# A change to a kernel

A Trainium2 kernel in raw Bass. Each change is traced through the code before it is run; then its result is given, and at the end why.

## The inputs

From the reference program:

~~~python
kernel_name = 'mk_xattn_seq_d4_seqx_r4_0947b1'
~~~

The reference program's inputs, by name, type and shape:

~~~text
x: float32 [4, 512, 256]
ctx_1024: float32 [4, 512, 256]
mask_BxSxS_ik0: int32 [4, 512, 512]
mask_BxSxS2_if1: int32 [4, 512, 512]
mask_BxSxS2_ik0: int32 [4, 512, 512]
L0_xattn_Wq1: float32 [16, 256, 16]
L0_xattn_Wk1: float32 [16, 256, 16]
L0_xattn_Wv1: float32 [16, 256, 16]
L0_xattn_Wq2: float32 [16, 256, 16]
L0_xattn_Wk2: float32 [16, 256, 16]
L0_xattn_Wv2: float32 [16, 256, 16]
L0_xattn_ln1_g: float32 [256]
L0_xattn_ln1_b: float32 [256]
L0_xattn_ln2_g: float32 [256]
L0_xattn_ln2_b: float32 [256]
L0_xattn_ln3_g: float32 [256]
L0_xattn_ln3_b: float32 [256]
L0_xattn_fc1_w: float32 [256, 256]
L0_xattn_fc1_b: float32 [256]
L0_xattn_fc2_w: float32 [256, 256]
L0_xattn_fc2_b: float32 [256]
L1_xattn_norm1_w: float32 [256]
L1_xattn_norm2_w: float32 [256]
L1_xattn_norm3_w: float32 [256]
L1_xattn_sa_wq: float32 [256, 256]
L1_xattn_sa_wk: float32 [256, 256]
L1_xattn_sa_wv: float32 [256, 256]
L1_xattn_sa_wo: float32 [256, 256]
L1_xattn_ca_wq: float32 [256, 256]
L1_xattn_ca_wk: float32 [256, 256]
L1_xattn_ca_wv: float32 [256, 256]
L1_xattn_ca_wo: float32 [256, 256]
L1_xattn_gate_w: float32 [8, 256]
L1_xattn_exp_w1: float32 [8, 1024, 256]
L1_xattn_exp_w2: float32 [8, 256, 1024]
L1_xattn_sh_w1: float32 [1024, 256]
L1_xattn_sh_w2: float32 [256, 1024]
L2_xattn_sa_wq: float32 [256, 256]
L2_xattn_sa_bq: float32 [256]
L2_xattn_sa_wk: float32 [256, 256]
L2_xattn_sa_bk: float32 [256]
L2_xattn_sa_wv: float32 [256, 256]
L2_xattn_sa_bv: float32 [256]
L2_xattn_sa_wo: float32 [256, 256]
L2_xattn_sa_bo: float32 [256]
L2_xattn_ca_wq: float32 [256, 256]
L2_xattn_ca_bq: float32 [256]
L2_xattn_ca_wk: float32 [256, 256]
L2_xattn_ca_bk: float32 [256]
L2_xattn_ca_wv: float32 [256, 256]
L2_xattn_ca_bv: float32 [256]
L2_xattn_ca_wo: float32 [256, 256]
L2_xattn_ca_bo: float32 [256]
L2_xattn_ff_w1: float32 [256, 1024]
L2_xattn_ff_b1: float32 [1024]
L2_xattn_ff_w2: float32 [1024, 256]
L2_xattn_ff_b2: float32 [256]
L2_xattn_ln1_g: float32 [256]
L2_xattn_ln1_b: float32 [256]
L2_xattn_ln2_g: float32 [256]
L2_xattn_ln2_b: float32 [256]
L2_xattn_ln3_g: float32 [256]
L2_xattn_ln3_b: float32 [256]
L3_xattn_Wq: float32 [256, 256]
L3_xattn_bq: float32 [256]
L3_xattn_Wk: float32 [256, 256]
L3_xattn_bk: float32 [256]
L3_xattn_Wv: float32 [256, 256]
L3_xattn_bv: float32 [256]
L3_xattn_gamma: float32 [256]
L3_xattn_beta: float32 [256]
~~~

## The kernel

This version passes the check below. Parts that the changes do not touch are left out, as marked.

~~~python
from contextlib import ExitStack
import concourse.bass as bass
from concourse import mybir
F32 = mybir.dt.float32
F32R = mybir.dt.float32r
BF16 = mybir.dt.bfloat16
I32 = mybir.dt.int32
U32 = mybir.dt.uint32
ALU = mybir.AluOpType
ACT = mybir.ActivationFunctionType
AX = mybir.AxisListType
B, S, D = 4, 512, 256
P = 128
KB = D // P
QT = S // P
NT = B * QT
E, HID = 8, 4 * D
HB = HID // P
SLOTS = 512
G = SLOTS // P
GS = 2 * G
BIG = float(2 ** 66)
WQ, WK, WV, WO, WEND = 0, 256, 512, 768, 1024
SELW = 512 + 64
PARTS = ((0, 0), (1, 0), (0, 1))
ROW_HIGH, ROW_PEN, ROW_LOW = 3, 7, 35
# ... lines 27 to 29 left out
        self.name, self.dk, self.causal, self.mask, self.length = name, dk, causal, mask, length
# ... lines 31 to 34 left out
        self.couples = self.per_group // 2
        self.halves = QT * self.couples
# ... lines 37 to 44 left out
ATT = [
# ... lines 46 to 61 left out
FEED = {"f0": Feed(D // P, masked=True), "moe": Feed(HB, E + 1), "f2": Feed(HB)}
ORDER = ["a0", "a1", "f0", "a2", "a3", "moe", "a4", "a5", "f2", "a6"]
BLOCKS = [["a0", "a1"], ["f0"], ["a2", "a3"], ["moe"], ["a4", "a5"], ["f2"], ["a6"]]
PER_TURN = 2
TURNS = E // PER_TURN
class Signal:
    def __init__(self, sem, per, unit=1, after=None):
        self.sem, self.per, self.unit, self.base = sem, per, unit, {}
# ... lines 70 to 74 left out
    def at(self, st, b, k):
        b, off = b if isinstance(b, tuple) else (b, 0)
        per = self.per.get(st, 0) * self.unit
        return b * per + (self.base[st] + off * per + k * self.unit)
class Tally:
    def __init__(self, sem, unit=1):
        self.sem, self.unit, self.count, self.value = sem, unit, 0, {}
    def mark(self, *key):
        self.count += self.unit
        self.value[key] = self.count
    def at(self, *key):
        return self.sem, self.value.get(key, 0)
# ... lines 87 to 89 left out
def timetable(a):
    h, out = a.halves, []
    step = h // 4
    for qt in range(QT):
# ... lines 94 to 101 stand in the diff
    out += [(2 * h, "cnld", 2, 0), (2 * h, "tokens", 2, 0), (2 * h + 2 * step, "norms", 2, 0),
            (2 * h + 3 * step, "kvld", 2, 0), (3 * h, "x", 2, 0), (3 * h, "x", 2, 1)]
    out += [(3 * h + step, "c", 2, 0), (3 * h + step, "c", 2, 1), (3 * h + 2 * step, "q", 2, 0),
            (3 * h + 3 * step, "k", 2, 0)]
    out += [(0, "wload", 0, 0), (1, "wscale", 0, 0), (2 * h + 3, "rawload", 0, 0)]
    return out
def wanted(work, a, st, b, first):
# ... lines 109 to 114 left out
def schedule(stages, base):
    units = [(st, b) for st in stages for b in range(B)]
    end = base + len(units)
    halves = ATT[int(stages[0][1:])].halves
    couples = halves // QT
    for j in range(4 * base - 6, 4 * end + 2):
# ... lines 121 to 124 left out
        for t, work, ahead, n in timetable(ATT[int(stages[0][1:])]):
            beside.setdefault(t, []).append((work, ahead, n))
        for h in range(halves):
            if there(j):
                yield ("ST", j, h)
            if there(j + 2):
                yield ("S", j + 2, h)
# ... lines 132 to 138 stand in the diff
                k = m + ahead
                if base <= k < end:
                    st, b = units[k - base]
                    if wanted(work, ATT[int(st[1:])], st, b, st == stages[0]):
                        yield (work, k, n)
            kb = h // couples - 1
            if h % couples == 0:
                if kb >= 0 and there(j):
# ... lines 147 to 153 stand in the diff
        return ctx.enter_context(nc.sbuf_tensor(name, shape, dt))
    def sem(name):
        return ctx.enter_context(nc.semaphore(name))
# ... lines 157 to 163 left out
    def tally(name, unit=1):
        return Tally(sem(name), unit)
# ... lines 166 to 168 left out
    wcol = sb("wcol", [P, 2, 6], F32)
# ... lines 170 to 176 left out
    identf = sb("identf", [P, P], F32)
# ... lines 178 to 196 left out
    OB = ctx.enter_context(nc.psum_tensor("outputs", [P, S], F32))
    RING = [SB[n // 2][:, n % 2, :] for n in range(4)]
    OUTS = [RB[0], RB[1], OB, RB[2]]
    c_first = sem("c_first")
    c_const = sem("c_const")
    c_x0 = sem("c_x0")
    c_x = sem("c_x")
# ... lines 204 to 209 stand in the diff
    c_rD = tally("c_rD")
    c_st = tally("c_st")
    c_exp = tally("c_exp")
# ... lines 213 to 220 stand in the diff
    c_sums = tally("c_sums")
    c_normed = tally("c_normed")
    c_cn = tally("c_cn", 16)
    c_cs = tally("c_cs")
    c_kv = tally("c_kv", 16)
    c_mask = tally("c_mask", 16)
    c_maskb = tally("c_maskb")
# ... lines 228 to 267 left out
    def wait_x(eng, st, b):
        before = ORDER[ORDER.index(st) - 1]
# ... lines 270 to 296 left out
    def centre(dve, st, b, qt):
        r = qt % 2
        dve.wait_ge(c_rstd.sem, c_rstd.at(st, b, qt + 1))
        dve.wait_ge(c_xout.sem, c_xout.at(st, b, max(qt - 1, 0)))
        dve.tensor_scalar(xh[:, r, :], y[:, r, :], mv[:, r, 0:1], rstd[:, r, :], ALU.subtract,
                          ALU.mult).then_inc(c_xh.sem, 1)
    def load_expert(sp, st, e):
        f = FEED[st]
        if f.experts == 1:
            sp.dma_start(wcolf[:, 0:f.hb], io[f"{st}col"]).then_inc(c_rawb, 16)
            sp.dma_start(wrowf[:, :, :], io[f"{st}row"]).then_inc(c_rawb, 16)
        src = io[f"{st}w"] if f.experts == 1 else io[f"{st}w"][bass.ds(e, 1), :, :].rearrange("o p n -> (o p) n")
        sp.dma_start(raw[:, 0:f.width], src).then_inc(c_raw, 16)
    def attention_block(mem, stages):
        def sb(name, shape, dt):
            return mem.enter_context(nc.sbuf_tensor(f"{name}_{stages[0]}", shape, dt))
        base = sum(B * len(s) for s in BLOCKS[:BLOCKS.index(stages)] if s[0][0] == "a")
        units = {base + n: unit for n, unit in enumerate((st, b) for st in stages for b in range(B))}
        a0 = att[stages[0]]
        heads, slot, group, couples, halves = a0.heads, a0.slot, a0.per_group, a0.couples, a0.halves
        first, last = stages[0] == ORDER[0], stages[-1] == ORDER[-1]
        length = a0.length
        masked = a0.mask is not None
        number = sum(s[0][0] == "a" for s in BLOCKS[:BLOCKS.index(stages)])
# ... lines 321 to 332 stand in the diff
        o = sb("o", [P, 2, D], F32)
        oTn = sb("oTn", [P, 2, KB, P], F32)
        rinv = sb("rinv", [P, heads, 1], F32)
# ... lines 336 to 339 left out
        if length:
            cn = sb("cn", [P, QT, D], F32)
            amax = sb("amax", [P, 2, QT], F32)
            qz = sb("qz", [P, 2, 32], F32R)
# ... lines 344 to 348 left out
        work = list(schedule(stages, base))
        ring, turns = {}, []
        for kind, j, n in work:
# ... lines 352 to 355 left out
            elif kind in RINGED:
                ring[kind, j, n] = len(turns)
                by = "D" if kind == "V" and att[units[j][0]].bias else RINGED[kind][n]
                turns.append(({"A": c_rA, "D": c_rD}[by], (kind, j, n)))
        for given, key in turns:
            c_ring.mark(*key)
            given.mark(*key)
# ... lines 363 to 369 stand in the diff
                c_exp.mark(j, n)
            if kind == "PV":
                c_pv.mark(j, n)
            if kind == "oT":
# ... lines 374 to 386 stand in the diff
                if a.length:
                    c_keep.mark(j)
                if a.kv == "mctx":
                    c_cs.mark(j)
                if a.rms:
                    c_squares.mark(j)
# ... lines 393 to 406 left out
            if kind == "ln":
# ... lines 408 to 412 left out
                if last and n == QT - 1:
                    c_out.mark(j)
            if kind == "y" and not att[units[j][0]].ln:
                x_done[(*units[j], n)] = c_rD.at("y", j, n)
        def scores_bank(j, h):
            return SB[((j - 4 * base) * halves + h) % 2]
        def halves_before(j, h, n):
            return divmod(j * halves + h - n, halves)
# ... lines 421 to 427 stand in the diff
                k = n % 2
                sp.dma_start(wt[:, k, :, :], io[f"w{n}"]).then_inc(c_w[k], 16)
                sp.dma_start(wcol[:, k, :], io[f"col{n}"]).then_inc(c_w[k], 16)
                sp.dma_start(wrow[:, k, :, :], io[f"row{n}"]).then_inc(c_w[k], 16)
            def same(src, count):
                return src.unsqueeze(1).to_broadcast([src.shape[0], count, src.shape[1]])
# ... lines 434 to 468 stand in the diff
                sp.dma_start(identf[:, :], io["identf"]).then_inc(c_first, 16)
                weights(0)
                for dst, name in ((identb, "identb"), (causal, "causal"), (iota, "iota"), (gw, "gw"),
                                  (iota8, "iota8"), (norm3, "norm3")):
# ... lines 473 to 484 stand in the diff
                if kind == "mrows":
                    minimum_rows(j)
                if kind == "kvld":
                    _, b, _, _ = stage_of(j)
                    sp.wait_ge(*c_ring.at("V", j - 1, 1))
                    sp.dma_start(kvT[:, :, :], io["ctxT"][b:b + 1, :, :, :]
                                 .rearrange("o p k n -> (o p) k n")).then_inc(c_kv.sem, 16)
                if kind == "cnld":
                    _, b, _, _ = stage_of(j)
                    sp.wait_ge(*c_ring.at("c", j - 1, 1))
                    sp.dma_start(cn[:, :, :], io["ctx"][b:b + 1, :, :]
                                 .rearrange("o (q p) d -> p (o q) d", p=P)).then_inc(c_cn.sem, 16)
                if kind == "maskld":
                    _, b, a, _ = stage_of(j)
# ... lines 499 to 501 left out
                if kind == "wload":
                    st, b, _, _ = stage_of(j)
                    before = ORDER[ORDER.index(st) - 1]
# ... lines 505 to 508 left out
                if kind == "ln" and last and n == QT - 1:
                    _, b, _, _ = stage_of(j)
# ... lines 511 to 517 left out
        def _(pool):
            def scale(n):
                a, k = ATT[n], n % 2
                wait_weights(pool, n)
                wq = wt[:, k, :, WQ:WK]
                pool.tensor_scalar(wq, wq, -a.dk ** -0.5, None, ALU.mult)
                pool.tensor_scalar(wcol[:, k, 0:KB], wcol[:, k, 0:KB], -a.dk ** -0.5, None, ALU.mult)
                pool.drain()
                pool.sem_inc(c_ready, 1)
            if first:
                for s in (c_xs, c_sq, c_rstd, c_xout):
                    pool.sem_inc(s.sem, s.start)
                for eps, column in eps_of.items():
                    pool.memset(column, eps)
# ... lines 532 to 544 stand in the diff
                    scale(int(st[1:]) + 1)
                if kind == "tokens":
                    st, b, a, _ = stage_of(j)
                    tiles = X[:, b * QT:(b + 1) * QT, :]
                    if a.rms:
                        wait_x(pool, st, b)
                        pool.wait_ge(*c_ring.at("x", j - 1, 1))
                        pool.tensor_tensor(xs[:, :, :], tiles, tiles, ALU.mult).then_inc(c_squares.sem, 1)
                    if a.kv == "mctx":
                        pool.wait_ge(*c_keep.at(j))
                        pool.wait_ge(*c_cn.at(j))
                        pool.tensor_tensor(cn[:, :, :], cn[:, :, :], keep[:, 1, b * QT:(b + 1) * QT].unsqueeze(2)
                                           .to_broadcast([P, QT, D]), ALU.mult).then_inc(c_cs.sem, 1)
                if kind == "norms":
                    st, b, a, _ = stage_of(j)
                    pool.wait_ge(*c_sums.at(j))
                    pool.tensor_tensor(rs4[:, :], ms[:, :], minus_half[:, :], ALU.pow)
                    pool.drain()
# ... lines 563 to 565 left out
                if kind == "maskcv":
                    pool.wait_ge(*c_mask.at(j))
                    pool.wait_ge(*c_rD.at("S", 4 * (j - 2) + 3, halves - 1, 1))
# ... lines 569 to 583 left out
        def _(pe):
            def bank_free(*key):
                n = ring[key]
                if n >= 3:
                    given, before = turns[n - 3]
                    pe.wait_ge(*given.at(*before))
            def key_scores(j, h):
                m, u = divmod(j, 4)
                _, _, a, _ = stage_of(m)
# ... lines 593 to 597 left out
                for e in range(2):
                    rows, g = a.place(u, 2 * p + e)
                    last = pe.matmul(scores_bank(j, h)[:, e, q0:S], K[rows, g, kb * P:(kb + 1) * P],
                                     Q[rows, g, q0:S], start=True, stop=not (a.causal or a.mask is not None))
                if not (a.causal or a.mask is not None):
                    last.then_inc(c_st.sem, 1)
            def key_penalties(j, h):
                m, u = divmod(j, 4)
                _, _, a, _ = stage_of(m)
                kb, _ = divmod(h, couples)
                q0 = a.since(kb)
                if a.mask is not None and u == 0 and h == 0:
                    pe.wait_ge(*c_rA.at("mT", m, QT - 1))
                for e in range(2):
                    out = scores_bank(j, h)[:, e, :]
                    if a.causal:
                        last = pe.matmul(out[:, q0:q0 + P], causal[:, :], identb[:, :], start=False, stop=True)
                    if a.mask is not None:
                        last = pe.matmul(out, identb[:, :], maskT[:, m % 2, kb, :], start=False, stop=True)
                if a.causal or a.mask is not None:
                    last.then_inc(c_st.sem, 1)
            def query_scores(j, n):
                m, u = divmod(j, 4)
                _, _, a, _ = stage_of(m)
# ... lines 622 to 628 stand in the diff
                    last = pe.matmul(bank("S", j, n, e)[:, 0:w], Q[rows, g, qt * P:(qt + 1) * P],
                                     K[rows, g, 0:w], start=True, stop=not a.causal)
                    if not a.causal:
                        last.then_inc(c_ring.sem, 1)
                if a.causal:
                    for e in range(2):
                        pe.matmul(bank("S", j, n, e)[:, w - P:w], identb[:, :], causal[:, :],
                                  start=False, stop=True).then_inc(c_ring.sem, 1)
            def outputs(j, kb):
                m, u = divmod(j, 4)
                _, _, a, _ = stage_of(m)
                q0 = a.since(kb)
                pe.wait_ge(*c_exp.at(j, (kb + 1) * couples - 1))
                if kb == 0:
                    pe.wait_ge(*c_oT.at(j - 1))
                    if u == 0:
                        given = c_rD if a.bias else c_rA
                        pe.wait_ge(*given.at("V", m, 1))
                for x in range(group):
                    c = (u * group + x) * slot
                    last = pe.matmul(OB[x * slot:(x + 1) * slot, q0:S], V[:, m % 2, kb, c:c + slot],
                                     probT[:, kb % 2, x, q0:S], start=(kb == 0), stop=(kb == QT - 1))
                last.then_inc(c_pv.sem, 1)
            if first:
# ... lines 653 to 660 stand in the diff
                if kind == "exp":
                    key_penalties(j, n)
                if kind == "S":
                    query_scores(j, n)
                if kind == "PV":
                    outputs(j, n)
                if kind not in RINGED:
                    continue
# ... lines 669 to 676 stand in the diff
                    if n == 0:
                        if a.rms:
                            pe.wait_ge(*c_normed.at(j))
                        else:
                            wait_x(pe, st, b)
                    for qt in range(QT):
                        src = xs[:, qt, :] if a.rms else X[:, b * QT + qt, :]
                        last = pe.transpose(out[:, qt * P:(qt + 1) * P], src[:, n * P:(n + 1) * P], identf[:, :])
                if kind == "c":
                    if n == 0:
                        pe.wait_ge(*c_cs.at(j))
                    for qt in range(QT):
                        last = pe.transpose(out[:, qt * P:(qt + 1) * P], cn[:, qt, n * P:(n + 1) * P], identf[:, :])
                if kind in ("q", "k"):
                    if n == 0 and kind == "q":
                        pe.wait_ge(c_ready, int(st[1:]) + 1)
                        pe.wait_ge(*c_rA.at("x", j, 0))
                        pe.wait_ge(*c_rD.at("x", j, 1))
                    if n == 0 and kind == "k" and a.kv == "ctx":
                        pe.wait_ge(*c_kv.at(j))
                    if n == 0 and kind == "k" and a.kv == "mctx":
                        pe.wait_ge(*c_rA.at("c", j, 0))
                        pe.wait_ge(*c_rD.at("c", j, 1))
                    src = xT if kind == "q" or a.kv == "self" else kvT
                    c0 = (WQ if kind == "q" else WK) + n * P
                    for kb in range(KB):
                        last = pe.matmul(out[:, :], wt[:, k, kb, c0:c0 + P], src[:, kb, :],
                                         start=(kb == 0), stop=(kb == KB - 1))
                if kind == "V":
                    src = xT if a.kv == "self" else kvT
                    for e in range(2):
                        t = 2 * n + e
                        for kb in range(KB):
                            last = pe.matmul(out[:, e * D:(e + 1) * D], src[:, kb, t * P:(t + 1) * P],
                                             wt[:, k, kb, WV:WO], start=(kb == 0), stop=(kb == KB - 1))
                if kind == "mT":
                    if n == 0:
                        pe.wait_ge(*c_maskb.at(j))
                    for qt in range(QT):
                        last = pe.matmul(out[:, qt * P:(qt + 1) * P], maskb[:, j % 2, qt, n * P:(n + 1) * P],
                                         identb[:, :], start=True, stop=True)
                if kind == "len":
                    pe.wait_ge(*c_qz.at(j, n))
# ... lines 720 to 726 stand in the diff
                    for g in range(G):
                        last = pe.transpose(out[:, g * P:(g + 1) * P], oT[:, g, n * P:(n + 1) * P], identf[:, :])
                if kind == "ot":
                    pe.wait_ge(*c_rD.at("on", j, n))
                    for kb in range(KB):
                        last = pe.transpose(out[:, kb * P:(kb + 1) * P], o[:, n % 2, kb * P:(kb + 1) * P],
                                            identf[:, :])
                if kind == "y":
                    pe.wait_ge(*c_rA.at("ot", j, n))
                    for kb in range(KB):
                        last = pe.matmul(out[:, 0:D], oTn[:, n % 2, kb, :], wt[:, k, kb, WO:WEND],
                                         start=(kb == 0), stop=(kb == KB - 1))
                last.then_inc(c_ring.sem, 1)
        @block.scalar
        def _(act):
# ... lines 742 to 748 stand in the diff
                    _, _, a, _ = stage_of(m)
                    kb, p = divmod(n, couples)
                    q0 = a.since(kb)
# ... lines 752 to 754 left out
                    act.activation(probT[:, kb % 2, 2 * p:2 * p + 2, q0:S], scores_bank(j, n)[:, :, q0:S], ACT.Exp,
                                   bias=0.0, scale=-1.0).then_inc(c_exp.sem, 1)
                if kind == "oT":
                    m, u = divmod(j, 4)
                    act.wait_ge(*c_pv.at(j, QT - 1))
                    if u == 0:
# ... lines 761 to 771 stand in the diff
                if kind == "x" and n == 0:
                    act.wait_ge(*c_ring.at("x", j, 0))
                    if a.rms:
                        act.wait_ge(c_ready, int(st[1:]) + 1)
                        act.activation(xT[:, 0, :], bank("x", j, 0)[:, :], ACT.Identity, bias=0.0,
                                       scale=wcol[:, k, 4:5]).then_inc(c_rA.sem, 1)
                    else:
                        act.activation(xT[:, 0, :], bank("x", j, 0)[:, :], ACT.Copy).then_inc(c_rA.sem, 1)
                if kind == "c" and n == 0:
# ... lines 781 to 796 stand in the diff
                                   bank("V", j, n)[:, :].rearrange("p (t h s) -> p t h s", t=2, s=a.dk), ACT.Copy)\
                        .then_inc(c_rA.sem, 1)
                if kind == "mT":
                    act.wait_ge(*c_ring.at("mT", j, n))
                    act.activation(maskT[:, j % 2, n, :], bank("mT", j, n)[:, :], ACT.Copy).then_inc(c_rA.sem, 1)
                if kind == "ot":
                    act.wait_ge(*c_ring.at("ot", j, n))
                    act.wait_ge(*c_ring.at("y", j, n - 2))
                    act.activation(oTn[:, n % 2, :, :].rearrange("p k n -> p (k n)"), bank("ot", j, n)[:, 0:D],
                                   ACT.Copy).then_inc(c_rA.sem, 1)
        @block.vector
# ... lines 808 to 815 stand in the diff
                    .then_inc(c_rD.sem, 1)
                dve.drain()
                dve.tensor_reduce(lens[:, 0:1], nz[:, :], AX.X, ALU.add)
                dve.drain()
                dve.reciprocal(lens[:, 1:2], lens[:, 0:1])
                dve.tensor_scalar(nz[:, :], iota[0:8, :], lens[:, 0:1], BIG, ALU.is_ge, ALU.mult)
                dve.drain()
                dve.tensor_scalar(lens[:, 2:3], lens[:, 1:2], 0.0, None, ALU.mult)
# ... lines 824 to 830 stand in the diff
                dve.drain()
                dve.bn_stats(bn[:, r, :], y[:, r, :])
                dve.drain()
                dve.bn_aggr(mv[:, r, :], bn[:, r, :]).then_inc(c_mean.sem, 1)
            if first:
                for s in (c_ss, c_var, c_xh, c_tlow, c_wlow, c_low, c_hD):
                    dve.sem_inc(s.sem, s.start)
                dve.memset(selz[:, :], 0.0)
# ... lines 839 to 848 stand in the diff
                    _, _, a, _ = stage_of(m)
                    qt, p = divmod(n, couples)
                    w = a.width(qt)
# ... lines 852 to 859 stand in the diff
                            least = dve.tensor_reduce(out, sc, AX.X, ALU.min)
                        else:
# ... lines 862 to 873 stand in the diff
                which = int(st[1:])
                if kind == "tokens" and a.length:
                    wait_x(dve, st, b)
                    dve.tensor_reduce(amax[:, which, :], X[:, b * QT:(b + 1) * QT, :], AX.X, ALU.max,
                                      apply_absolute_value=True)
                    dve.drain()
                    dve.tensor_scalar(keep[:, which, b * QT:(b + 1) * QT], amax[:, which, :], 0.0, None,
                                      ALU.is_gt).then_inc(c_keep.sem, 1)
                if kind == "norms":
                    dve.wait_ge(*c_squares.at(j))
                    dve.tensor_reduce(ss[:, :], xs[:, :, :], AX.X, ALU.add)
                    dve.drain()
                    dve.tensor_scalar(ms[:, :], ss[:, :], 1.0 / D, 1e-5, ALU.mult, ALU.add).then_inc(c_sums.sem, 1)
                if kind == "x" and n == 1:
                    dve.wait_ge(*c_ring.at("x", j, 1))
                    if a.rms:
                        dve.wait_ge(c_ready, which + 1)
                        dve.tensor_scalar(xT[:, 1, :], bank("x", j, 1)[:, :], wcol[:, k, 5:6], None,
                                          ALU.mult).then_inc(c_rD.sem, 1)
                    else:
                        dve.tensor_copy(xT[:, 1, :], bank("x", j, 1)[:, :]).then_inc(c_rD.sem, 1)
                if kind == "c" and n == 1:
                    dve.wait_ge(*c_ring.at("c", j, 1))
                    dve.tensor_copy(kvT[:, 1, :], bank("c", j, 1)[:, :]).then_inc(c_rD.sem, 1)
                if kind in ("q", "k"):
                    col = n + (KB if kind == "k" else 0)
                    if n == 0 and kind == "q":
# ... lines 901 to 910 stand in the diff
                                      bank("V", j, n)[:, :].rearrange("p (t h s) -> p t h s", t=2, s=a.dk),
                                      wrow[:, k, 0, :].rearrange("p (h s) -> p h s", s=a.dk).unsqueeze(1)
                                      .to_broadcast([P, 2, heads, a.dk]), ALU.add).then_inc(c_rD.sem, 1)
                if kind == "len":
                    lengths(j, n)
                if kind == "on":
                    view = bank("on", j, n)[:, :].rearrange("p (h s) -> p h s", s=slot)
                    dve.wait_ge(*c_ring.at("on", j, n))
                    dve.reciprocal(rinv[:, :, :], view[:, :, a.dk:a.dk + 1])
                    dve.drain()
                    if a.length:
                        dve.tensor_scalar(rinv[:, :, :], rinv[:, :, :], keep[:, which, b * QT + n:b * QT + n + 1],
                                          None, ALU.mult)
                        dve.drain()
                    if a.wo:
                        dve.wait_ge(*c_ring.at("ot", j, n - 2))
                    dve.tensor_tensor(o[:, n % 2, :].rearrange("p (h s) -> p h s", s=a.dk), view[:, :, 0:a.dk],
                                      rinv[:, :, :].to_broadcast([P, heads, a.dk]), ALU.mult).then_inc(c_rD.sem, 1)
                    if not a.wo:
                        dve.drain()
                        dve.tensor_tensor(y[:, n % 2, :], o[:, n % 2, :], tile(b, n), ALU.add)
                        moments_of(j, n)
                if kind == "y":
                    dve.wait_ge(*c_ring.at("y", j, n))
# ... lines 935 to 948 left out
    def feed_block(mem, stages):
# ... lines 950 to 952 left out
        def sb(name, shape, dt):
            return mem.enter_context(nc.sbuf_tensor(f"{name}_{st}", shape, dt))
# ... lines 955 to 977 left out
        def landed(it, more):
            before = {"f0": 0, "moe": 1, "f2": 1 + FEED["moe"].experts}[st]
            return it * (16 * PER_TURN) + 16 * (before + more + 1)
        @block.sync
        def _(sp):
# ... lines 983 to 988 left out
        def _(pool):
# ... lines 990 to 1006 left out
        def _(pe):
            def turn(it, base, experts):
                total = experts * f.blocks
                for m in range(total + f.ahead):
                    if m < total:
                        slot, unit, n = m // f.blocks, m // f.hb % QT, m % f.hb
                        bank = RING[m % 4]
# ... lines 1014 to 1016 left out
                        for kb in range(KB):
                            for a, c in PARTS:
                                last = pe.matmul(bank, w1(slot, a, kb, n), tokens[:, c, kb, unit * S:(unit + 1) * S],
# ... lines 1020 to 1023 left out
                    if i >= 0:
                        slot, unit, n = i // f.blocks, i // f.hb, i % f.hb
                        pe.wait_ge(c_low.sem, c_low.at(st, it, base + i + 1))
                        for t in range(QT):
                            if n == 0:
                                pe.wait_ge(c_hD.sem, c_hD.at(st, it, max(unit - 1, 0) * QT + (t + 1 if unit else 0)))
                            for a, c in PARTS:
                                last = pe.matmul(OUTS[t][:, 0:D], hidden[:, i % 4, a, t * P:(t + 1) * P],
# ... lines 1032 to 1035 left out
            def logits(b):
# ... lines 1037 to 1039 left out
                for t in range(b * QT, (b + 1) * QT):
                    for kb in range(KB):
                        for a in range(2):
                            last = pe.matmul(OUTS[3][:, t * 2 * E:(t + 1) * 2 * E],
# ... lines 1044 to 1268 left out
    for n, (wq, wk, wv, wo, bq, bk, bv, bo, g, be, nw) in enumerate(ws):
# ... lines 1270 to 1272 left out
    for st, w1, b1, w2, b2, g, be in (
            ("f0", v[L0 + "fc1_w"].T, v[L0 + "fc1_b"], v[L0 + "fc2_w"].T, v[L0 + "fc2_b"],
             v[L0 + "ln3_g"], v[L0 + "ln3_b"]),
            ("f2", v[L2 + "ff_w1"], v[L2 + "ff_b1"], v[L2 + "ff_w2"], v[L2 + "ff_b2"],
             v[L2 + "ln3_g"], v[L2 + "ln3_b"])):
# ... lines 1278 to 1295 left out
        which = column // dk % 4
# ... lines 1297 to 1306 left out
~~~

## The check

Each version is built for the chip and then run in the instruction-level simulator with its race detector on. The run must end, and the outputs must be finite and agree with the reference within bounds. A version can fail by a data race, a semaphore race, a deadlock, NaN or inf, wrong values, a read of memory that it has not written, or a refusal by the build. The simulator fills memory that was never written with NaN and refuses most reads of bytes that still belong to an earlier tile.

## Change 1, to the kernel above

~~~diff
--- before.py
+++ after.py
@@ -94,8 +94,8 @@
         out += [(2 + qt, "on", -1, qt), (3 + qt, "ot", -1, qt), (4 + qt, "y", -1, qt),
                 (qt + (5 if a.wo else 3), "ln", -1, qt)]
     for u in range(QT):
-        out += [(u * h + 1, "oT", 0, u - 1), (u * h + 1, "m", 0, u + 1),
-                (u * h + step, "mrows", 0, u + 1), (u * h + step, "stack", 0, u + 3)]
+        out += [(u * h + 1, "oT", 0, u - 1), (u * h, "stack", 0, u + 3),
+                (u * h, "split", 0, u + 1), (u * h + 1, "m", 0, u + 1), (u * h + 1, "mrows", 0, u + 1)]
     out += [(6, "len", 1, 0), (h + 6, "len", 1, 1), (6, "maskld", 1, 0), (10, "maskcv", 1, 0)]
     out += [(h + 1, "q", 1, 1), (h + 2 * step, "k", 1, 1), (2 * h + 1, "V", 1, 0), (2 * h + 2 * step, "V", 1, 1)]
     out += [(2 * h + n * step, "mT", 1, n) for n in range(QT)]
@@ -132,7 +132,7 @@
             if there(j):
                 yield ("exp", j, h)
             for work, ahead, n in beside.get(u * halves + h, []):
-                if work in ("oT", "stack", "m", "mrows"):
+                if work in ("oT", "stack", "split", "m", "mrows"):
                     if there(4 * m + n):
                         yield (work, 4 * m + n, 0)
                     continue
@@ -147,7 +147,7 @@
                     yield ("PV", j, kb)
                 if kb < 0 and there(j - 1):
                     yield ("PV", j - 1, QT - 1)
-RINGED = {"x": "AD", "c": "AD", "q": "DD", "k": "DD", "V": "AA", "len": "DD", "m": "DD", "on": "DDDD",
+RINGED = {"x": "AD", "c": "AD", "q": "DD", "k": "DD", "V": "AA", "len": "DD", "m": "AA", "on": "DDDD",
           "ot": "AAAA", "y": "DDDD", "mT": "AAAA"}
 def build(nc, io, ctx):
     def sb(name, shape, dt):
@@ -204,6 +204,7 @@
     c_w = [sem("c_weights0"), sem("c_weights1")]
     c_ready = sem("c_ready")
     c_blank = sem("c_blank")
+    c_fixed = sem("c_fixed")
     c_static = sem("c_static")
     c_ring = tally("c_ring")
     c_rA = tally("c_rA")
@@ -213,8 +214,8 @@
     c_pv = tally("c_pv")
     c_oT = tally("c_oT")
     c_hi = tally("c_hi")
-    c_mhi = tally("c_mhi")
-    c_stack = [tally("c_stack0", 16), tally("c_stack1", 16)]
+    c_split = tally("c_split")
+    c_stack = [tally(f"c_stack{n}", 16) for n in range(4)]
     c_mrows = [tally("c_mrows0", 16), tally("c_mrows1", 16)]
     c_keep = tally("c_keep")
     c_squares = tally("c_squares")
@@ -321,12 +322,14 @@
         xs = sb("xs", [P, QT, D], F32)
         xT = sb("xT", [P, KB, S], F32)
         kvT = sb("kvT", [P, KB, S], F32)
-        parts = sb("parts", [P, 2, KB, 2, S], F32R)
-        Q = sb("Q", [P, GS, S], F32R)
-        K = sb("K", [P, GS, S], F32R)
-        fixed = sb("fixed", [P, 2, S], F32)
-        negm = sb("negm", [P, 3, 32], F32)
-        mrow = sb("mrow", [P, 2, 2, P], F32R)
+        parts = sb("parts", [P, KB, 4, S], F32R)
+        high, low = {"q": 1, "k": 2}, {"q": 0, "k": 3}
+        stacks = sb("stacks", [P, GS, 2, S], F32R)
+        Q, K = stacks[:, :, 0, :], stacks[:, :, 1, :]
+        fixed = sb("fixed", [32, 2, S], F32)
+        negm = sb("negm", [P, 3, QT, group], F32)
+        mx = sb("mx", [P, 2, QT, 32], F32R)
+        mrow = sb("mrow", [8, 2, S], F32R)
         V = sb("V", [P, 2, QT, SLOTS], F32)
         probT = sb("probT", [P, 2, group, S], F32)
         oT = sb("oT", [P, G, S], F32)
@@ -363,7 +366,7 @@
         def bank(*key):
             return RB[ring[key] % 3]
         def stack_transfers():
-            return 15 if length else 13
+            return 9 if length else 7
         for kind, j, n in work:
             if kind == "exp":
                 c_st.mark(j, n)
@@ -374,13 +377,13 @@
                 c_oT.mark(j)
             if kind in "qk":
                 c_hi.mark(kind, j, n)
-            if kind == "m":
-                c_mhi.mark(j)
+            if kind == "split":
+                c_split.mark(j)
             if kind == "stack":
                 for _ in range(stack_transfers()):
-                    c_stack[j % 2].mark(j)
+                    c_stack[j % 4].mark(j)
             if kind == "mrows":
-                for _ in range(group):
+                for _ in range(2):
                     c_mrows[j % 2].mark(j)
             if kind == "tokens":
                 a = att[units[j][0]]
@@ -421,7 +424,6 @@
         def stage_of(m):
             st, b = units[m]
             return st, b, att[st], int(st[1:]) % 2
-        blanks = 2 * (number + 1)
         @block.sync
         def _(sp):
             def weights(n):
@@ -434,35 +436,31 @@
             def stack(j):
                 m, u = divmod(j, 4)
                 blk = u // 2
-                done = c_stack[j % 2].sem
+                done = c_stack[j % 4].sem
                 sp.wait_ge(*c_hi.at("k", m, blk))
                 sp.wait_ge(*c_rD.at("k", m, blk))
                 if j >= 4 * base + 4:
                     sp.wait_ge(*c_st.at(j - 4, halves - 1))
-                for dst, kind, order in ((Q, 0, (0, 1, 0)), (K, 1, (0, 0, 1))):
-                    for n, part in enumerate(order):
-                        for t in range(2):
-                            c = 64 * (u % 2) + 32 * t
-                            sp.dma_start(dst[n:P:4, 2 * u + t, :].bitcast(F32),
-                                         parts[c:c + 32, kind, blk, part, :].bitcast(F32)).then_inc(done, 16)
-                sp.dma_start(Q[ROW_HIGH:P:32, 2 * u:2 * u + 2, :].bitcast(F32),
+                for n, which in enumerate((slice(1, 3), slice(0, 3, 2), slice(1, 4, 2))):
+                    for t in range(2):
+                        c = 64 * (u % 2) + 32 * t
+                        sp.dma_start(stacks[n:P:4, 2 * u + t, :, :].bitcast(F32),
+                                     parts[c:c + 32, blk, which, :].bitcast(F32)).then_inc(done, 16)
+                sp.dma_start(stacks[ROW_HIGH:P:32, 2 * u:2 * u + 2, 0, :].bitcast(F32),
                              same(fixed[0:4, 0, :], 2)).then_inc(done, 16)
                 if length:
                     sp.wait_ge(*c_pen.at(m, blk))
                     for t in range(2):
                         c = 4 * (u % 2) + 2 * t
-                        sp.dma_start(K[ROW_PEN:P:64, 2 * u + t, :].bitcast(F32),
+                        sp.dma_start(stacks[ROW_PEN:P:64, 2 * u + t, 1, :].bitcast(F32),
                                      pen[c:c + 2, blk, :].bitcast(F32)).then_inc(done, 16)
             def minimum_rows(j):
                 u = j % 4
                 done = c_mrows[j % 2].sem
-                sp.wait_ge(*c_rD.at("m", j, 0))
-                sp.wait_ge(*c_mhi.at(j))
-                for part, row in ((0, ROW_HIGH), (1, ROW_LOW)):
-                    for e in range(group // 2 if group == 4 else 1):
-                        dst = Q[row + 64 * e:row + 64 * e + 1, 2 * u:2 * u + 2, :].bitcast(F32)
-                        sp.dma_start(dst.rearrange("p t (q n) -> p (t q) n", q=QT),
-                                     mrow[8 * e:8 * e + 8, j % 2, part, :].bitcast(F32)).then_inc(done, 16)
+                sp.wait_ge(*c_rA.at("m", j, 0))
+                for t in range(2):
+                    sp.dma_start(stacks[ROW_HIGH:P:32, 2 * u + t, 0, :].bitcast(F32),
+                                 mrow[4 * t:4 * t + 4, j % 2, :].bitcast(F32)).then_inc(done, 16)
             if first:
                 tokens = io["x"].rearrange("b (q p) d -> p (b q) d", p=P)
                 sp.dma_start(X[:, 0:QT, :], tokens[:, 0:QT, :]).then_inc(c_x0, 16)
@@ -473,12 +471,14 @@
                     sp.dma_start(dst[(slice(None),) * len(dst.shape)], io[name]).then_inc(c_const, 16)
                 sp.dma_start(X[:, QT:NT, :], tokens[:, QT:NT, :]).then_inc(c_x, 16)
                 weights(1)
-            sp.wait_ge(c_blank, blanks)
-            sp.dma_start(K[ROW_HIGH:P:32, :, :].bitcast(F32),
-                         same(fixed[0:4, 1, :], GS)).then_inc(c_static, 16)
-            sp.dma_start(Q[ROW_PEN:P:64, :, :].bitcast(F32),
+            sp.wait_ge(c_fixed, number + 1)
+            sp.dma_start(stacks[ROW_HIGH:P:4, :, :, :].rearrange("p g a n -> p (g a) n").bitcast(F32),
+                         same(fixed[0:32, 0, :], 2 * GS)).then_inc(c_static, 16)
+            sp.wait_ge(c_static, 48 * number + 16)
+            sp.dma_start(stacks[ROW_HIGH:P:32, :, 1, :].bitcast(F32), same(fixed[0:4, 1, :], GS)).then_inc(c_static, 16)
+            sp.dma_start(stacks[ROW_PEN:P:64, :, 0, :].bitcast(F32),
                          same(fixed[0:2, 1 if length else 0, :], GS)).then_inc(c_static, 16)
-            sp.wait_ge(c_static, 32 * (number + 1))
+            sp.wait_ge(c_static, 48 * (number + 1))
             for kind, j, n in work:
                 if kind == "stack":
                     stack(j)
@@ -532,13 +532,13 @@
                 pool.memset(minus_half[:, :], -0.5)
                 pool.drain()
             pool.memset(fixed[:, 0, :], 0.0)
-            pool.memset(fixed[:, 1, :], 1.0)
+            pool.memset(fixed[:, 1, :], 1.0).then_inc(c_fixed, 1)
+            if first:
+                scale(0)
             pool.memset(V[:, :, :, :], 0.0)
             pool.drain()
             pool.memset(V[:, :, :, :].rearrange("p n t (h s) -> p (n t h) s", s=slot)[:, :, a0.dk:a0.dk + 1], 1.0)\
                 .then_inc(c_blank, 1)
-            if first:
-                scale(0)
             for kind, j, n in work:
                 if kind == "wscale":
                     st, _, _, _ = stage_of(j)
@@ -622,7 +622,9 @@
                 qt, p = divmod(n, couples)
                 w = a.width(qt)
                 if n == 0:
-                    pe.wait_ge(*c_stack[j % 2].at(j))
+                    pe.wait_ge(*c_stack[j % 4].at(j))
+                    if j == 0:
+                        pe.wait_ge(c_const, 96)
                 for e in range(2):
                     rows, g = a.place(u, 2 * p + e)
                     bank_free("S", j, n, e)
@@ -653,8 +655,6 @@
                 for s in (c_turned, c_hid, c_h):
                     pe.sem_inc(s.sem, s.start)
                 pe.wait_ge(c_first, 16)
-                pe.wait_ge(c_const, 96)
-            pe.wait_ge(c_static, 32 * (number + 1))
             for kind, j, n in work:
                 if kind == "ST":
                     key_scores(j, n)
@@ -669,8 +669,11 @@
                 bank_free(kind, j, n)
                 out = bank(kind, j, n)
                 if kind == "m":
-                    pe.wait_ge(*c_rD.at("S", j, halves - 1, 1))
-                    pe.transpose(out[0:32, 0:P], negm[:, j % 3, :], identf[:, :]).then_inc(c_ring.sem, 1)
+                    pe.wait_ge(*c_split.at(j))
+                    for qt in range(QT):
+                        last = pe.transpose(out[0:32, qt * P:(qt + 1) * P], mx[:, j % 2, qt, :].bitcast(F32),
+                                            identf[:, :])
+                    last.then_inc(c_ring.sem, 1)
                     continue
                 st, b, a, k = stage_of(j)
                 if kind == "x":
@@ -720,7 +723,7 @@
                     pe.wait_ge(*c_hi.at("k", j, n))
                     pe.wait_ge(*c_rD.at("k", j, n))
                     for part, other in PARTS:
-                        last = pe.matmul(out[0:32, :], qz[:, part, :], parts[:, 1, n, other, :],
+                        last = pe.matmul(out[0:32, :], qz[:, part, :], parts[:, n, (high, low)[other]["k"], :],
                                          start=((part, other) == PARTS[0]), stop=((part, other) == PARTS[-1]))
                 if kind == "on":
                     pe.wait_ge(*c_oT.at(4 * j + 3))
@@ -742,7 +745,6 @@
             if first:
                 for s in (c_thigh, c_whigh, c_high):
                     act.sem_inc(s.sem, s.start)
-            act.wait_ge(c_blank, blanks)
             for kind, j, n in work:
                 if kind == "exp":
                     m, u = divmod(j, 4)
@@ -761,11 +763,9 @@
                         act.wait_ge(*c_ring.at("on", m - 1, QT - 1))
                     act.activation(oT[:, u, :], OB[:, :], ACT.Copy).then_inc(c_oT.sem, 1)
                 if kind == "m":
-                    rows = QT * group
                     act.wait_ge(*c_ring.at("m", j, 0))
                     act.wait_ge(*c_mrows[j % 2].at(j - 2))
-                    act.activation(mrow[0:rows, j % 2, 0, :], bank("m", j, 0)[0:rows, 0:P], ACT.Copy, scale=-1.0)\
-                        .then_inc(c_mhi.sem, 1)
+                    act.activation(mrow[:, j % 2, :], bank("m", j, 0)[0:8, :], ACT.Copy).then_inc(c_rA.sem, 1)
                 if kind not in ("x", "c", "q", "k", "V", "mT", "ot"):
                     continue
                 st, b, a, k = stage_of(j)
@@ -781,16 +781,18 @@
                     act.wait_ge(*c_ring.at("c", j, 0))
                     act.activation(kvT[:, 0, :], bank("c", j, 0)[:, :], ACT.Copy).then_inc(c_rA.sem, 1)
                 if kind in ("q", "k"):
-                    which, col = "qk".index(kind), n + (KB if kind == "k" else 0)
+                    col = n + (KB if kind == "k" else 0)
                     act.wait_ge(*c_ring.at(kind, j, n))
                     if n == 0 and kind == "q":
                         act.wait_ge(c_ready, int(st[1:]) + 1)
                     if j > base:
                         before = 4 * (j - 1) + 2 * n + 1
-                        act.wait_ge(*c_stack[before % 2].at(before))
-                    act.activation(parts[:, which, n, 0, :], bank(kind, j, n)[:, :], ACT.Identity,
+                        act.wait_ge(*c_stack[before % 4].at(before))
+                    act.activation(parts[:, n, high[kind], :], bank(kind, j, n)[:, :], ACT.Identity,
                                    bias=wcol[:, k, col:col + 1], scale=1.0).then_inc(c_hi.sem, 1)
                 if kind == "V" and not a.bias:
+                    if j == base and n == 0:
+                        act.wait_ge(c_blank, number + 1)
                     act.wait_ge(*c_ring.at("V", j, n))
                     act.activation(V[:, j % 2, 2 * n:2 * n + 2, :].rearrange("p t (h s) -> p t h s", s=slot)
                                    [:, :, :, 0:a.dk],
@@ -808,8 +810,10 @@
         def _(dve):
             def lengths(j, blk):
                 dve.drain()
+                if j == 0 and blk == 0:
+                    dve.wait_ge(c_const, 96)
                 dve.wait_ge(*c_hi.at("q", j, blk))
-                dve.tensor_tensor(qz[:, :, :], parts[:, 0, blk, :, 0:1].bitcast(F32).to_broadcast([P, 2, 32]),
+                dve.tensor_tensor(qz[:, :, :], parts[:, blk, 1::-1, 0:1].bitcast(F32).to_broadcast([P, 2, 32]),
                                   selz[:, :].unsqueeze(1).to_broadcast([P, 2, 32]), ALU.mult).then_inc(c_qz.sem, 1)
                 dve.wait_ge(*c_ring.at("len", j, blk))
                 dve.tensor_scalar(nz[:, :], bank("len", j, blk)[0:8, :], 0.0, None, ALU.not_equal)\
@@ -824,7 +828,7 @@
                 dve.drain()
                 if j > base:
                     before = 4 * (j - 1) + 2 * blk + 1
-                    dve.wait_ge(*c_stack[before % 2].at(before))
+                    dve.wait_ge(*c_stack[before % 4].at(before))
                 dve.tensor_scalar(pen[:, blk, :], nz[:, :], lens[:, 2:3], None, ALU.add).then_inc(c_pen.sem, 1)
             def moments_of(j, n):
                 r = n % 2
@@ -839,10 +843,7 @@
                 dve.drain()
                 dve.wait_ge(c_first, 16)
                 dve.tensor_reduce(selz[:, 0:8], identf[:, :].rearrange("p (n d) -> p n d", d=16), AX.X, ALU.add)
-                dve.wait_ge(c_const, 96)
-            dve.memset(negm[:, :, :], 0.0)
-            dve.memset(K[:, :, :].bitcast(F32), 0.0)
-            dve.memset(Q[:, :, :].bitcast(F32), 0.0).then_inc(c_blank, 1)
+            dve.memset(mx[:, :, :, :].bitcast(F32), 0.0)
             for kind, j, n in work:
                 if kind == "S":
                     m, u = divmod(j, 4)
@@ -852,8 +853,7 @@
                     if a.mask is not None and u == 0 and n == 0:
                         dve.wait_ge(*c_maskb.at(m))
                     for e in range(2):
-                        c = (e * couples + p) * QT + qt
-                        out = negm[:, j % 3, c:c + 1]
+                        out = negm[:, j % 3, qt, 2 * p + e:2 * p + e + 1]
                         sc = bank("S", j, n, e)[:, 0:w]
                         dve.wait_ge(*c_ring.at("S", j, n, e))
                         if a.mask is None:
@@ -862,12 +862,15 @@
                             least = dve.tensor_tensor_reduce(sc, sc, maskb[:, m % 2, qt, :], 1.0, BIG * 2, ALU.add,
                                                              ALU.min, out)
                         least.then_inc(c_rD.sem, 1)
-                if kind == "m":
-                    rows = QT * group
-                    dve.wait_ge(*c_mhi.at(j))
-                    dve.scalar_tensor_tensor(out=mrow[0:rows, j % 2, 1, :], in0=bank("m", j, 0)[0:rows, 0:P],
-                                             scalar=-1.0, in1=mrow[0:rows, j % 2, 0, :].bitcast(F32),
-                                             op0=ALU.mult, op1=ALU.subtract).then_inc(c_rD.sem, 1)
+                if kind == "split":
+                    apart = 8 // group
+                    dve.wait_ge(*c_ring.at("m", j - 2, 0))
+                    dve.drain()
+                    dve.tensor_scalar(mx[:, j % 2, :, 0:8:apart], negm[:, j % 3, :, :], -1.0, None, ALU.mult)
+                    dve.drain()
+                    dve.scalar_tensor_tensor(out=mx[:, j % 2, :, 1:8:apart], in0=negm[:, j % 3, :, :], scalar=-1.0,
+                                             in1=mx[:, j % 2, :, 0:8:apart].bitcast(F32), op0=ALU.mult,
+                                             op1=ALU.subtract).then_inc(c_split.sem, 1)
                 if kind not in ("tokens", "norms", "x", "c", "q", "k", "V", "len", "on", "y", "ln"):
                     continue
                 st, b, a, k = stage_of(j)
@@ -901,10 +904,12 @@
                         dve.wait_ge(c_ready, which + 1)
                     dve.wait_ge(*c_hi.at(kind, j, n))
                     dve.scalar_tensor_tensor(
-                        out=parts[:, "qk".index(kind), n, 1, :], in0=bank(kind, j, n)[:, :],
-                        scalar=wcol[:, k, col:col + 1], in1=parts[:, "qk".index(kind), n, 0, :].bitcast(F32),
+                        out=parts[:, n, low[kind], :], in0=bank(kind, j, n)[:, :],
+                        scalar=wcol[:, k, col:col + 1], in1=parts[:, n, high[kind], :].bitcast(F32),
                         op0=ALU.add, op1=ALU.subtract).then_inc(c_rD.sem, 1)
                 if kind == "V" and a.bias:
+                    if j == base and n == 0:
+                        dve.wait_ge(c_blank, number + 1)
                     dve.wait_ge(*c_ring.at("V", j, n))
                     dve.tensor_tensor(V[:, j % 2, 2 * n:2 * n + 2, :].rearrange("p t (h s) -> p t h s", s=slot)
                                       [:, :, :, 0:a.dk],
~~~

### Trace

1. The hunks in order:
 - `timetable`: "stack" moves to `u*h`; "split" is new at `u*h`; "m" and "mrows" are at `u*h+1`.
 - `schedule`: "split" joins the per-unit kinds.
 - `RINGED`: "m" goes from "DD" to "AA".
 - Semaphores: `c_fixed` and `c_split` are new, `c_mhi` is gone, `c_stack` becomes four.
 - Buffers: `parts` is reordered; `stacks` replaces the tensors Q and K; `fixed` has 32 partitions; `negm`, `mx` and `mrow` are new or reshaped.
 - Tallies: 7 or 9 transfers per stack, 2 per mrows.
 - sync: `stack`, `minimum_rows` and the static rows.
 - gpsimd: `c_fixed`, `scale(0)` earlier.
 - tensor: waits moved, four transposes for "m", `parts` index in "len".
 - scalar: "m" copy, `parts` index, `c_blank` wait moved to V.
 - vector: `lengths`, removed memsets, `negm` index, "split", `parts`, V wait.

2. Schedule. Slot j yields ST(j,0), S(j+2,0), exp(j,0), then stack(j+3) and split(j+1); at h=1 come oT(j-1), m(j+1), mrows(j+1). All halves of S(j+1) ran in slot j-1. First trip: stack(4·base) falls in slot 4·base-3, split(4·base) in slot 4·base-1. The range opens at 4·base-6, and k(base,0) is at `3h+3*step` of slot group base-2, that is slot 4·base-5, before the stack that needs it. k(m,1) at `h+2*step` precedes stack u=2 at 3h. With length, "len" at 6 and h+6 precedes stacks at h=8 and 3h=24.

3. Can the engines block each other? stack(j+3) waits `c_st.at(j-1, halves-1)`, issued in slot j-1. split(j+1) waits m(j-1). m(j+1) waits split(j+1). The scalar m waits m's ring entry and mrows(j-1). mrows(j+1) waits `c_rA`. Every wait points earlier in the one list that all engines walk, so these added waits form no cycle. oT(j-1) at h=1 needs PV(j-1,3), yielded at h=0 of slot j.

4. Ring accounting. `RINGED["m"][0]` is "A", so the mark goes to `c_rA`, and the scalar copy carries `then_inc(c_rA.sem, 1)` once per m. The vector increment left with the old block. Counts agree, and bank reuse three turns later waits on the engine that reads the bank.

5. Do rows land correctly? Old `c = (e*couples+p)*QT+qt` put head (p,e) at row 64e of group 2u+p for group 4. New: apart=2, head x=2p+e has high in column 2x and low in 2x+1; `mrow[4*t:4*t+4]` to rows 3,35,67,99 gives t=p, rows 3+64e high, 35+64e low. For group 2: apart=4, columns 0,4 high and 1,5 low; t=e, rows 3 and 35, while rows 67 and 99 receive zeros from the `mx` memset. The signs match: high = -negm, low = -negm - high.

6. Stack content. `parts` order is q-low 0, q-high 1, k-high 2, k-low 3. `slice(1,3)` gives q-high/k-high; `slice(0,3,2)` q-low/k-high; `slice(1,4,2)` q-high/k-low. These equal the old orders (0,1,0) and (0,0,1). Each transfer is [32,2,512] on both sides. Count 3·2+1=7, plus 2 with length=9, equal to `stack_transfers`.

7. Never-written bytes in `stacks`? Rows 0,1,2 mod 4 come from the stack transfers. Rows 3 mod 4 are 32 rows (3..127), zeroed for all 8·2 planes by the first static DMA. The second and third overwrite some of these rows, and `wait_ge(c_static, 48*number+16)` stands between. The Trainium skill's DMA page says two DMAs are ordered only by the completion semaphore, and that wait supplies it. All three give 48; the final wait is 48·(number+1). The removed tensor-engine static wait is carried by sync's wait, then `c_stack`, then S.

8. `fixed`: only the second memset increments `c_fixed`, without a drain. Is the first complete? The GPSIMD page has each core finish its share before its next instruction, and completion requires all cores' writes to have drained. Both memsets use the same 32 partitions, hence the same cores, so the second's completion covers the first.

9. Semaphore ambiguity: stack(j+4) adds to `c_stack[j%4]` only after c_st(j), which follows the wait for stack(j). The scalar's wait `before=4*(j-1)+2*n+1` cannot be met by stack(4j+2n+1), since that one needs k(j,n) from the scalar engine itself. The even stack's reads of `parts` are covered too: q(m+1,0) is issued after S(4m,0), which waited for stack 4m, and the ring passes that on.

10. `mx` and `negm` hazards. split(j) writes `mx[:, j%2]` after ring m(j-2). The drain precedes the read of `negm[:, j%3]`; the next write of that slot, S(j+3), follows the drains of split(j+1) on the same queue. `negm` loses its memset, yet every (qt, 2p+e) is written. Columns 8 to 31 of `mx` come from the memset, and a second drain separates high from its use in low.

11. Moved waits. `c_const` is waited before S(0,0); the causal use follows on that queue. `lengths` at j=0 has its own wait because len(0,0) falls earlier. Later vector uses follow this wait on the same queue. `c_blank` is now one increment per block, matched by number+1 before the first V write; PE reads V after that write. `scale(0)` waits for weights issued before sync's `c_fixed` wait, so no circle forms.

12. Operands. `parts[:, blk, 1::-1, 0:1]` has step -512 and count 2, giving high then low as `qz` needs. The vector page names step ±1 among the conditions for a fast mode; it does not settle how the builder slices a negative step, so a small doubt remains. Four [128,32] transposes fill a 2 KiB bank; the copy reads 8 partitions by 512. Space grows by 1 KiB for `mx`, 2 KiB for `mrow`, less some of `negm`: under 3 KiB.

13. The lines for ST's mrows wait (593-597) are left out. The printed tallies for mrows match two transfers. No step reached a failure. The riskiest new access is the mrows write into rows that S(j) read; it closes through `sp.wait_ge(*c_rA.at("m", j, 0))`, since m follows S on the tensor queue. The forecast is a pass, with doubt over the reversed slice and unseen lines.

Verdict before the run: it passes the check (chance of passing: 75 in 100).

### Result

The version passed the check. It also gave the right result on a Trainium2 chip.

## Why change 1 passed

A near version failed with a semaphore race:

~~~text
SemaphoreRace: SP (I-99) increments semaphore 119:c_stack0 from 144 to 160 and is not ordered after PE (I-939)'s wait for it >= 144, which can be met by SP (I-75) (incremented it to 16), SP (I-76) (incremented it to 32), SP (I-77) (incremented it to 48), SP (I-78) (incremented it to 64), SP (I-79) (incremented it to 80), SP (I-80) (incremented it to 96), SP (I-81) (incremented it to 112), SP (I-83) (incremented it to 128), SP (I-84) (incremented it to 144) and also by SP (I-76) (incremented it to 32), SP (I-77) (incremented it to 48), SP (I-78) (incremented it to 64), SP (I-79) (incremented it to 80), SP (I-80) (incremented it to 96), SP (I-81) (incremented it to 112), SP (I-83) (incremented [cut]
~~~

From that version to this one:

~~~diff
--- before.py
+++ after.py
@@ -216,5 +216,5 @@
     c_hi = tally("c_hi")
     c_split = tally("c_split")
-    c_stack = [tally("c_stack0", 16), tally("c_stack1", 16)]
+    c_stack = [tally(f"c_stack{n}", 16) for n in range(4)]
     c_mrows = [tally("c_mrows0", 16), tally("c_mrows1", 16)]
     c_keep = tally("c_keep")
@@ -382,5 +382,5 @@
             if kind == "stack":
                 for _ in range(stack_transfers()):
-                    c_stack[j % 2].mark(j)
+                    c_stack[j % 4].mark(j)
             if kind == "mrows":
                 for _ in range(2):
@@ -437,5 +437,5 @@
                 m, u = divmod(j, 4)
                 blk = u // 2
-                done = c_stack[j % 2].sem
+                done = c_stack[j % 4].sem
                 sp.wait_ge(*c_hi.at("k", m, blk))
                 sp.wait_ge(*c_rD.at("k", m, blk))
@@ -623,5 +623,5 @@
                 w = a.width(qt)
                 if n == 0:
-                    pe.wait_ge(*c_stack[j % 2].at(j))
+                    pe.wait_ge(*c_stack[j % 4].at(j))
                     if j == 0:
                         pe.wait_ge(c_const, 96)
@@ -788,5 +788,5 @@
                     if j > base:
                         before = 4 * (j - 1) + 2 * n + 1
-                        act.wait_ge(*c_stack[before % 2].at(before))
+                        act.wait_ge(*c_stack[before % 4].at(before))
                     act.activation(parts[:, n, high[kind], :], bank(kind, j, n)[:, :], ACT.Identity,
                                    bias=wcol[:, k, col:col + 1], scale=1.0).then_inc(c_hi.sem, 1)
@@ -829,5 +829,5 @@
                 if j > base:
                     before = 4 * (j - 1) + 2 * blk + 1
-                    dve.wait_ge(*c_stack[before % 2].at(before))
+                    dve.wait_ge(*c_stack[before % 4].at(before))
                 dve.tensor_scalar(pen[:, blk, :], nz[:, :], lens[:, 2:3], None, ALU.add).then_inc(c_pen.sem, 1)
             def moments_of(j, n):
~~~

The place most likely to break was the reuse of a stack semaphore in the first stacks of a block. The only wait from the score work back to SP's `stack` stands under `if j >= 4 * base + 4`, so stacks 0 to 3 skip it.

The near version used `c_stack[j % 2]`, so stacks 0 and 2 shared `c_stack0`. The message lists nine increments to 144 (9 × 16, the count with `length`), then I-99's step to 160, likely stack 2's first transfer. Stack 2 waits for k(0,1), which precedes S(0,0) in the schedule. So nothing orders it after PE's wait for 144 or after stack 0's increments, and its early increments can fill in for an unfinished transfer of stack 0.

With `c_stack[j % 4]`, the next stack on stack j's semaphore is stack j+4. Within a block that stack first waits `c_st.at(j, halves - 1)`, and PE signals this after its wait for stack j. The checker's rule comes from the message; the Trainium skill's DMA page likewise warns against two in-flight DMAs sharing a semaphore. This version passed the check and was right on the chip; the near version's chip run is not run.

The trace in hindsight. Step 9 decided it. Its "only after c_st(j)" is too wide: stacks `4 * base` to `4 * base + 3` skip that wait. In a later block these reuse the earlier block's semaphores, and their k waits order them, because PE's k matmuls follow its earlier stack waits. Step 9 also leaves out vector's stack wait in `lengths`; the preceding even stack's `c_pen` wait orders it. Step 2's "h=8" rests on left-out lines for `per_group`, and step 13 names the unseen lines 593-597. The pass settles the reversed-slice doubt of step 12 and the unseen mrows wait.

To carry over. When DMA groups that are issued ahead share semaphores by index modulo a count, check that the next group on the same semaphore is ordered after the earlier group's consumer's wait or after the earlier group's increments, including the first groups that a guard exempts from that wait.
